# Two adaLN transformer layers with expert-mixture and local-attention feed-forward parts

A Trainium2 kernel in Tile, and a series of changes to it. Each change is traced through the code, then its result is given.

The kernel carries four sequences of 512 tokens through two modulated layers, with the 128 features on the partitions of `xT` and `zT`. The first layer runs causal attention with 16 heads in two passes: `maxima` finds each query's negated maximum, `shift` writes it into row `KA` of `qk`, and `outputs` recomputes the scores with keys on partitions and sums weights and values together. A dense evaluation of eight gated experts follows, then causal attention blended with a memory, then six blocks of windowed attention with a gated feed-forward. TensorE forms the matrix products in PSUM, ScalarE takes exponentials and copies, VectorE and GpSimd do the elementwise work. Every tile comes from a pool with a fixed number of slots per tag; a slot is reused when all accesses to its earlier tile are done, and the semaphores between engines are generated from the recorded reads and writes.

## The inputs

The reference program's inputs, by name, type and shape:

~~~text
L0_attn_x: float32 [4, 512, 128]
L0_attn_w_qkv: float32 [384, 128]
L0_attn_b_qkv: float32 [384]
L0_attn_w_out: float32 [128, 128]
L0_attn_b_out: float32 [128]
L0_ffn_Wg: float32 [128, 8]
L0_ffn_W1: float32 [8, 128, 256]
L0_ffn_b1: float32 [8, 256]
L0_ffn_W2: float32 [8, 256, 128]
L0_ffn_b2: float32 [8, 128]
L0_c: float32 [4, 128]
L0_wmod: float32 [128, 768]
L1_attn_Wq: float32 [128, 128]
L1_attn_Wk: float32 [128, 128]
L1_attn_Wv: float32 [128, 128]
L1_attn_Wo: float32 [128, 128]
L1_attn_bo: float32 [128]
L1_attn_betas: float32 [1, 4, 1, 1]
L1_attn_mem: float32 [4, 32, 32]
L1_attn_z: float32 [4, 32, 1]
L1_ffn_Wqkv: float32 [6, 128, 3072]
L1_ffn_q_scale: float32 [6, 64]
L1_ffn_k_scale: float32 [6, 64]
L1_ffn_Wo: float32 [6, 1024, 128]
L1_ffn_ln_g: float32 [6, 128]
L1_ffn_ln_b: float32 [6, 128]
L1_ffn_W1: float32 [6, 128, 682]
L1_ffn_b1: float32 [6, 682]
L1_ffn_W2: float32 [6, 341, 128]
L1_ffn_b2: float32 [6, 128]
L1_c: float32 [4, 128]
L1_wmod: float32 [128, 768]
~~~

## The kernel

This version passes the check below.

~~~python
from contextlib import ExitStack
import numpy as np
import concourse.bass as bass
import concourse.tile as tile
from concourse import mybir
from concourse._compat import with_exitstack
F32 = mybir.dt.float32
BF16 = mybir.dt.bfloat16
AF = mybir.ActivationFunctionType
ALU = mybir.AluOpType
AX = mybir.AxisListType
PSUM = bass.MemoryType.PSUM
B, S, D = 4, 512, 128
P = 128
NT = B * S
TB = S // P
H0, HD0 = 16, 8
KA = HD0 + 2
E, FH = 8, 256
H1, HD1 = 4, 32
DEPTH, HW, HDW, WIN = 6, 16, 64, 32
INNER = HW * HDW
NHP = HW // 2
DI = int(D * 4 * 2 / 3)
FCH = [(c * P, min(P, DI - c * P)) for c in range((DI + P - 1) // P)]
HALF = HDW // 2
GQ = 2 * WIN
GK = 3 * WIN
EPS = 1e-5
NEG = -1e30
@with_exitstack
def adaln_kernel(ctx: ExitStack, tc: tile.TileContext, a: dict):
    nc = tc.nc
    mm = nc.tensor.matmul
    tr = nc.tensor.transpose
    act = nc.scalar.activation
    vec, pool_e = nc.vector, nc.gpsimd
    const = ctx.enter_context(tc.tile_pool(name="const", bufs=1))
    state = ctx.enter_context(tc.tile_pool(name="state", bufs=1))
    ln = ctx.enter_context(tc.tile_pool(name="ln", bufs=2))
    def load(src, shape, name, pool=const, q=None, **kw):
        t = pool.tile(list(shape), F32, name=name, **kw)
        (q or nc.sync).dma_start(t, src)
        return t
    xT = [load(a["xT"][:, b * S : (b + 1) * S], [P, S], f"xT{b}", state) for b in range(B)]
    zT = [state.tile([P, S], F32, name=f"zT{b}") for b in range(B)]
    ident = load(a["ident"], [P, P], "ident")
    ident_b = const.tile([P, P], BF16, name="ident_b")
    vec.tensor_copy(ident_b, ident)
    cmask_b = const.tile([P, P], BF16, name="cmask_b")
    wmask_b = const.tile([P, 2, 4, GK], BF16, name="wmask_b")
    with tc.tile_pool(name="masks", bufs=1) as mp:
        vec.tensor_copy(cmask_b, load(a["cmask"], [P, P], "cmask_f", mp))
        pool_e.tensor_copy(wmask_b, load(a["wmask"], [P, 2, 4, GK], "wmask_f", mp))
    mean_w = const.tile([P, P], F32, name="mean_w")
    pool_e.memset(mean_w, 1.0 / D)
    ones_w = const.tile([P, P], F32, name="ones_w")
    pool_e.memset(ones_w, 1.0)
    mhalf = const.tile([P, 2 * HW], F32, name="mhalf")
    pool_e.memset(mhalf, -0.5)
    wls = [ctx.enter_context(tc.tile_pool(name="wl0", bufs=1))]
    early = ctx.enter_context(ExitStack())
    w0 = early.enter_context(tc.tile_pool(name="w0", bufs=1))
    wa = early.enter_context(tc.tile_pool(name="wa", bufs=1))
    conds = [
        (load(a[f"c{n}T"], [P, B], f"cT{n}", wa), load(a[f"wmod{n}"], [P, 6 * D], f"wmod{n}", wa))
        for n in range(2)
    ]
    wqk = load(a["wqk0"], [P, 2, 4, P], "wqk0", w0)
    bqk = load(a["bqk0"], [P, 2, 4], "bqk0", w0)
    pos = load(a["pos0"], [P, 2, S], "pos0", w0, nc.scalar)
    wv = load(a["wv0"], [P, D], "wv0", w0)
    bv = w0.tile([P, D], F32, name="bv0")
    nc.sync.dma_start(bv, a["bv0"].broadcast_to([P, D]))
    wo0 = load(a["wo0"], [P, D], "wo0", w0)
    bo0 = load(a["bo0"], [P, 1], "bo0", w0)
    wg = load(a["wg"], [P, E], "wg", wa)
    ew1 = load(a["ew1"], [P, E, FH], "ew1", wa)
    ew2 = load(a["ew2"], [P, E, 2, D], "ew2", wa, nc.scalar)
    eb1 = load(a["eb1"], [P, E, 2], "eb1", wa)
    eb2 = load(a["eb2"], [E, D], "eb2", wa)
    sel = load(a["sel"], [E, E, P], "sel", wa)
    low = wa.tile([P, E, E], F32, name="low")
    nc.sync.dma_start(low, a["low"].broadcast_to([P, E, E]))
    wqkv1 = load(a["wqkv1"], [P, 3, D], "wqkv1", wa)
    wo1 = load(a["wo1"], [P, D], "wo1", wa)
    bo1 = load(a["bo1"], [P, 1], "bo1", wa)
    gb = wa.tile([P, H1], F32, name="gb1")
    nc.sync.dma_start(gb, a["betas"].broadcast_to([P, H1]))
    mz = wa.tile([P, D + H1], F32, name="mz")
    pool_e.memset(mz, 0.0)
    for h in range(H1):
        r = slice(h * HD1, (h + 1) * HD1)
        nc.sync.dma_start(mz[r, h * HD1 : (h + 1) * HD1], a["mem"][h])
        nc.sync.dma_start(mz[r, D + h : D + h + 1], a["z"][h])
    def load_layer(l):
        wl = wls[l % 2]
        wqkv = load(a["Wqkv"][l], [P, 3 * INNER], "wqkv2", wl)
        wo = load(a["Wo"][l].rearrange("(h p) d -> p h d", p=P), [P, NHP, D], "wo2", wl)
        w1 = load(a["W1"][l], [P, 2 * DI], "w12", wl)
        w2 = wl.tile([P, len(FCH), D], F32, name="w22")
        for c, (r0, m) in enumerate(FCH):
            nc.sync.dma_start(w2[0:m, c, :], a["W2"][l, r0 : r0 + m, :])
        prm = load(a["prm"][l], [P, 9], "prm", wl)
        scl = wl.tile([P, 2, 2, HDW], F32, name="scl")
        for w, nm in enumerate(("q_scale", "k_scale")):
            row = a[nm][l : l + 1, :]
            nc.scalar.dma_start(scl[:, w, 0, :], row.broadcast_to([P, HDW]))
            nc.scalar.dma_start(scl[:, w, 1, 0:HALF], row[:, HALF:].broadcast_to([P, HALF]))
            nc.scalar.dma_start(scl[:, w, 1, HALF:], row[:, 0:HALF].broadcast_to([P, HALF]))
        return wqkv, wo, w1, w2, prm, scl
    layers = {0: load_layer(0)}
    rope = load(a["rope"], [P, 4, TB, HDW], "rope", const)
    def layernorm(src, ps, scale, bias, out):
        pm = ps.tile([P, S], F32, name="ln_ps", tag="small")
        mm(pm, mean_w, src, start=True, stop=True)
        xc = ln.tile([P, S], F32, name="ln_xc")
        vec.tensor_tensor(xc, src, pm, ALU.subtract)
        sq = ln.tile([P, S], F32, name="ln_sq")
        act(sq, xc, AF.Square)
        pv = ps.tile([P, S], F32, name="ln_ps", tag="small")
        for t in range(TB):
            mm(pv[:, t : t + 1], sq[:, t * P : (t + 1) * P], mean_w[:, 0:1], start=True, stop=True)
        rs = ln.tile([P, TB], F32, name="ln_rs")
        vec.tensor_scalar(rs, pv[:, 0:TB], EPS, None, ALU.add)
        rp = ln.tile([P, TB], F32, name="ln_rp")
        pool_e.tensor_tensor(rp, rs, mhalf[:, 0:TB], ALU.pow)
        dg = ln.tile([P, TB, P], F32, name="ln_dg")
        vec.tensor_tensor(
            dg,
            ident.unsqueeze(1).broadcast_to([P, TB, P]),
            rp.unsqueeze(2).broadcast_to([P, TB, P]),
            ALU.mult,
        )
        pb = ps.tile([P, S], F32, name="ln_ps", tag="small")
        mm(pb, ones_w, dg.rearrange("p t q -> p (t q)"), start=True, stop=True)
        xn = ln.tile([P, S], F32, name="ln_xn")
        vec.tensor_tensor(xn, xc, pb, ALU.mult)
        pool_e.tensor_scalar(out, xn, scale, bias, ALU.mult, ALU.add)
    def modulation(layer, ps):
        cT, wm = conds[layer]
        e = const.tile([P, B], F32, name=f"mod_e{layer}")
        act(e, cT, AF.Exp, scale=-1.0)
        vec.tensor_scalar(e, e, 1.0, None, ALU.add)
        vec.reciprocal(e, e)
        sl = const.tile([P, B], F32, name=f"mod_s{layer}")
        vec.tensor_tensor(sl, cT, e, ALU.mult)
        pm = ps.tile([P, S], F32, name="mod_ps", tag="small")
        for i in range(6):
            mm(pm[:, i * B : (i + 1) * B], wm[:, i * D : (i + 1) * D], sl, start=True, stop=True)
        mod = const.tile([P, 6, B], F32, name=f"mod{layer}")
        vec.tensor_copy(mod.rearrange("p s b -> p (s b)"), pm[:, 0 : 6 * B])
        for i in (1, 4):
            vec.tensor_scalar(mod[:, i, :], mod[:, i, :], 1.0, None, ALU.add)
        for i in (2, 5):
            g = mod[:, i, :]
            sg = const.tile([P, B], F32, name=f"mod_sg{layer}{i}")
            vec.tensor_scalar(sg, g, 0.0, 2.0, ALU.is_ge, ALU.mult)
            vec.tensor_scalar(sg, sg, -1.0, None, ALU.add)
            ab = const.tile([P, B], F32, name=f"mod_ab{layer}{i}")
            vec.scalar_tensor_tensor(ab, g, -1.0, g, ALU.mult, ALU.max)
            vec.tensor_scalar(ab, ab, 0.25, None, ALU.max)
            vec.tensor_tensor(g, sg, ab, ALU.mult)
        return mod
    def col(mod, i, b):
        return mod[:, i, b : b + 1]
    def pipeline(units, stages):
        last = max(lag for _, lag in stages)
        for i in range(len(units) + last):
            for f, lag in stages:
                if 0 <= i - lag < len(units):
                    f(units[i - lag])
    class Causal:
        def __init__(self, pools, qb, q, k, v, o, rs):
            self.ps_s, self.ps_t, self.work = pools
            self.qb, self.kl = qb, (qb + 1) * P
            self.q, self.k, self.v, self.o, self.rs = q, k, v, o, rs
        def scores(self):
            qb, kl = self.qb, self.kl
            s = self.ps_s.tile([P, S], F32, name="ca_s")
            mm(s[:, :kl], self.q, self.k[:, :kl], start=True, stop=False)
            mm(s[:, qb * P : kl], ident_b, cmask_b, start=False, stop=True)
            nm = self.work.tile([P, 1], F32, name="ca_nm", bufs=4)
            vec.reduce_max(nm, s[:, :kl], axis=AX.X, negate=True)
            self.p = self.work.tile([P, S], F32, name="ca_p", bufs=4)
            act(self.p[:, :kl], s[:, :kl], AF.Exp, bias=nm, accum_out=self.rs)
        def turn(self):
            kl = self.kl
            t = self.ps_t.tile([P, S], F32, name="ca_t")
            for kb in range(self.qb + 1):
                tr(t[:, kb * P : (kb + 1) * P], self.p[:, kb * P : (kb + 1) * P], ident)
            self.pt = self.work.tile([P, S], F32, name="ca_pt", bufs=3)
            vec.tensor_copy(self.pt[:, :kl], t[:, :kl])
        def values(self):
            for kb in range(self.qb + 1):
                mm(
                    self.o,
                    self.pt[:, kb * P : (kb + 1) * P],
                    self.v[:, kb, :],
                    start=(kb == 0),
                    stop=(kb == self.qb),
                )
    with ExitStack() as ph:
        io = ph.enter_context(tc.tile_pool(name="io0", bufs=2))
        work = ph.enter_context(tc.tile_pool(name="work0", bufs=2))
        ps = ph.enter_context(tc.tile_pool(name="ps0", bufs=1, space=PSUM))
        ps_s = ph.enter_context(tc.tile_pool(name="ps0s", bufs=3, space=PSUM))
        ps_o = ph.enter_context(tc.tile_pool(name="ps0o", bufs=1, space=PSUM))
        mod0 = modulation(0, ps)
        qks = (float(1.0 / np.sqrt(np.float32(HD0))), 1.0)
        bqs = w0.tile([P, 4], F32, name="bqs0")
        vec.tensor_scalar(bqs, bqk[:, 0, :], qks[0], None, ALU.mult)
        add = w0.tile([P, 2, 4, S], F32, name="add0")
        for w in range(2):
            for j in range(4):
                bc = bqs[:, j : j + 1] if w == 0 else bqk[:, 1, j : j + 1]
                pool_e.tensor_scalar(add[:, w, j, :], pos[:, w, :], bc, 1.0, ALU.add, ALU.mult)
        def project(b):
            hT = io.tile([P, S], F32, name="hT0")
            layernorm(xT[b], ps, col(mod0, 1, b), col(mod0, 0, b), hT)
            qk = io.tile([P, 2, 4, S], F32, name="qk0")
            for j in range(4):
                for w in range(2):
                    pp = ps.tile([P, S], F32, name="pp0", tag="small")
                    mm(pp, wqk[:, w, j, :], hT, start=True, stop=True)
                    vec.scalar_tensor_tensor(
                        qk[:, w, j, :], pp, qks[w], add[:, w, j, :], ALU.mult, ALU.add
                    )
            pv = ps.tile([P, S], F32, name="pv0", tag="small")
            for t in range(TB):
                mm(pv[:, t * P : (t + 1) * P], hT[:, t * P : (t + 1) * P], wv, start=True, stop=True)
            v = io.tile([P, TB, H0 + 3, HD0 + 1], F32, name="v0")
            pool_e.memset(v[:, :, H0:, :], 0.0)
            pool_e.memset(v[:, :, 0:H0, HD0 : HD0 + 1], 1.0)
            for t in range(TB):
                vec.tensor_tensor(
                    v[:, t, 0:H0, 0:HD0],
                    pv[:, t * P : (t + 1) * P].rearrange("p (h d) -> p h d", h=H0),
                    bv.rearrange("p (h d) -> p h d", h=H0),
                    ALU.add,
                )
            v = v.rearrange("p t h d -> p t (h d)")
            return qk, v
        proj, peak, sums = {}, {}, {}
        def maxima(unit):
            b, j = unit
            if b not in proj:
                proj[b] = project(b)
            qk = proj[b][0]
            nm = work.tile([P, 4, TB], F32, name="nm0", bufs=3)
            for qb in range(TB):
                kl = (qb + 1) * P
                for gp in range(2):
                    s = ps_s.tile([P, 2, S], F32, name="s0", tag="s")
                    for x in range(2):
                        r = slice(32 * (2 * gp + x), 32 * (2 * gp + x) + 32)
                        mm(s[:, x, :kl], qk[r, 0, j, qb * P : kl], qk[r, 1, j, :kl], start=True, stop=False)
                    for x in range(2):
                        mm(s[:, x, qb * P : kl], ident_b, cmask_b, start=False, stop=True)
                    vec.reduce_max(nm[:, 2 * gp : 2 * gp + 2, qb], s[:, :, :kl], axis=AX.X, negate=True)
            peak[unit] = nm
        def shift(unit):
            b, j = unit
            pt = ps.tile([P, S], F32, name="nt0", tag="small")
            tr(pt[0 : 4 * TB, 0:P], peak.pop(unit).rearrange("p g t -> p (g t)"), ident)
            nt = work.tile([4 * TB, P], F32, name="ntS", bufs=2)
            vec.tensor_copy(nt, pt[0 : 4 * TB, 0:P])
            qk = proj[b][0]
            for g in range(4):
                nc.sync.dma_start(
                    qk[32 * g + KA : 32 * g + KA + 1, 0, j, :].rearrange("p (t q) -> p t q", t=TB),
                    nt[g * TB : (g + 1) * TB, :],
                )
        def outputs(unit):
            b, j = unit
            qk, v = proj[b]
            o = ps_o.tile([P, S], F32, name="o0")
            for kb in range(TB):
                k0 = kb * P
                n = S - k0
                for gp in range(2):
                    s = ps_s.tile([P, 2, S], F32, name="s0", tag="s")
                    for x in range(2):
                        r = slice(32 * (2 * gp + x), 32 * (2 * gp + x) + 32)
                        mm(s[:, x, :n], qk[r, 1, j, k0 : k0 + P], qk[r, 0, j, k0:], start=True, stop=False)
                    for x in range(2):
                        mm(s[:, x, 0:P], cmask_b, ident_b, start=False, stop=True)
                    p = work.tile([P, 2, S], F32, name="p0", bufs=3)
                    act(p[:, :, :n], s[:, :, :n], AF.Exp)
                    for x in range(2):
                        g = 2 * gp + x
                        mm(
                            o[32 * g : 32 * g + 32, k0:],
                            v[:, kb, (4 * g + j) * (HD0 + 1) : (4 * g + j) * (HD0 + 1) + 32],
                            p[:, x, :n],
                            start=(kb == 0),
                            stop=(kb == TB - 1),
                            skip_group_check=True,
                        )
            oS = work.tile([P, S], F32, name="oS0", bufs=4)
            vec.tensor_copy(oS, o)
            sums[unit] = oS
            if j == 3:
                merge(b)
        def merge(b):
            os_ = [sums.pop((b, j)) for j in range(4)]
            oT = work.tile([P, S], F32, name="oT0", bufs=1)
            for t in range(TB):
                ts = slice(t * P, (t + 1) * P)
                pt = ps.tile([P, 4, P], F32, name="ot0", tag="small")
                for j in range(4):
                    tr(pt[:, j, :], os_[j][:, ts], ident)
                pg = pt.rearrange("p j (g e) -> p g j e", g=4)
                rr = work.tile([P, 4, 4, 1], F32, name="rr0")
                vec.reciprocal(rr, pg[:, :, :, HD0 : HD0 + 1])
                on = work.tile([P, 4, 4, HD0], F32, name="on0")
                vec.tensor_tensor(on, pg[:, :, :, 0:HD0], rr.broadcast_to([P, 4, 4, HD0]), ALU.mult)
                to = ps.tile([P, S], F32, name="to0", tag="small")
                tr(to[:, 0:P], on.rearrange("p g j d -> p (g j d)"), ident)
                nc.scalar.copy(oT[:, ts], to[:, 0:P])
            py = ps.tile([P, S], F32, name="py0", tag="small")
            mm(py, wo0, oT, start=True, stop=True)
            y = io.tile([P, S], F32, name="y0", bufs=1)
            vec.tensor_scalar(y, py, bo0, col(mod0, 2, b), ALU.add, ALU.mult)
            pool_e.tensor_tensor(xT[b], xT[b], y, ALU.add)
        pipeline(
            [(b, j) for b in range(B) for j in range(4)],
            [(maxima, 0), (shift, 0), (outputs, 2)],
        )
    with ExitStack() as ph:
        io = ph.enter_context(tc.tile_pool(name="io0f", bufs=2))
        work = ph.enter_context(tc.tile_pool(name="work0f", bufs=3))
        ps = ph.enter_context(tc.tile_pool(name="ps0f", bufs=2, space=PSUM))
        ps_h = ph.enter_context(tc.tile_pool(name="ps0h", bufs=2, space=PSUM))
        ps_b = ph.enter_context(tc.tile_pool(name="ps0b", bufs=2, space=PSUM))
        ps_o = ph.enter_context(tc.tile_pool(name="ps0fo", bufs=2, space=PSUM))
        for b in range(B):
            hT = io.tile([P, S], F32, name="hT0f")
            layernorm(xT[b], ps, col(mod0, 4, b), col(mod0, 3, b), hT)
            pl = ps.tile([P, S], F32, name="pl", tag="small")
            for t in range(TB):
                mm(pl[:, t * E : (t + 1) * E], hT[:, t * P : (t + 1) * P], wg, start=True, stop=True)
            pl3 = pl[:, 0 : TB * E].rearrange("p (t e) -> p t e", t=TB)
            nm = work.tile([P, TB], F32, name="r_nm")
            vec.reduce_max(nm, pl3, axis=AX.X, negate=True)
            ex = work.tile([P, TB, E], F32, name="r_ex")
            vec.tensor_tensor(ex, pl3, nm.unsqueeze(2).broadcast_to([P, TB, E]), ALU.add)
            act(ex, ex, AF.Exp)
            rank = work.tile([P, TB * E], F32, name="r_rank")
            cmp = work.tile([P, TB, E, E], F32, name="r_cmp")
            eq = work.tile([P, TB, E, E], F32, name="r_eq")
            for t in range(TB):
                other = ex[:, t, :].unsqueeze(1).broadcast_to([P, E, E])
                own = ex[:, t, :].unsqueeze(2).broadcast_to([P, E, E])
                vec.tensor_tensor(cmp[:, t], other, own, ALU.is_gt)
                vec.tensor_tensor(eq[:, t], other, own, ALU.is_equal)
                vec.tensor_tensor(eq[:, t], eq[:, t], low, ALU.mult)
            cf = cmp.rearrange("p t e f -> p (t e f)")
            vec.tensor_tensor(cf, cf, eq.rearrange("p t e f -> p (t e f)"), ALU.add)
            vec.reduce_sum(rank, cmp.rearrange("p t e f -> p (t e) f"), axis=AX.X)
            exf = ex.rearrange("p t e -> p (t e)")
            vec.scalar_tensor_tensor(exf, rank, 1.5, exf, ALU.is_lt, ALU.mult)
            sm = work.tile([P, TB], F32, name="r_sm")
            vec.reduce_sum(sm, ex, axis=AX.X)
            vec.reciprocal(sm, sm)
            vec.tensor_tensor(ex, ex, sm.unsqueeze(2).broadcast_to([P, TB, E]), ALU.mult)
            pt = ps.tile([P, S], F32, name="r_pt", tag="small")
            for t in range(TB):
                tr(pt[0:E, t * P : (t + 1) * P], ex[:, t, :], ident)
            sT = io.tile([E, S], F32, name="sT")
            nc.scalar.copy(sT, pt[0:E, :])
            po = ps_o.tile([P, S], F32, name="po")
            mm(po, eb2, sT, start=True, stop=False)
            for e in range(E):
                pb = ps_b.tile([P, S], F32, name="pb")
                mm(pb, sel[:, e, :], sT, start=True, stop=True)
                for c in range(2):
                    p1 = ps_h.tile([P, S], F32, name="p1")
                    mm(p1, ew1[:, e, c * P : (c + 1) * P], hT, start=True, stop=True)
                    h1 = work.tile([P, S], F32, name="h1")
                    act(h1, p1, AF.Relu, bias=eb1[:, e, c : c + 1])
                    hs = work.tile([P, S], F32, name="hs")
                    vec.tensor_tensor(hs, h1, pb, ALU.mult)
                    mm(po, ew2[:, e, c, :], hs, start=False, stop=(e == E - 1 and c == 1))
            vec.scalar_tensor_tensor(xT[b], po, col(mod0, 5, b), xT[b], ALU.mult, ALU.add)
    with ExitStack() as ph:
        io = ph.enter_context(tc.tile_pool(name="io1", bufs=2))
        work = ph.enter_context(tc.tile_pool(name="work1", bufs=2))
        ps = ph.enter_context(tc.tile_pool(name="ps1", bufs=1, space=PSUM))
        ps_s = ph.enter_context(tc.tile_pool(name="ps1s", bufs=2, space=PSUM))
        ps_t = ph.enter_context(tc.tile_pool(name="ps1t", bufs=2, space=PSUM))
        ps_o = ph.enter_context(tc.tile_pool(name="ps1o", bufs=2, space=PSUM))
        mod1 = modulation(1, ps)
        g1 = wa.tile([P, H1], F32, name="g1")
        act(g1, gb, AF.Exp, scale=-1.0)
        vec.tensor_scalar(g1, g1, 1.0, None, ALU.add)
        vec.reciprocal(g1, g1)
        g1c = wa.tile([P, H1], F32, name="g1c")
        vec.tensor_scalar(g1c, g1, -1.0, 1.0, ALU.mult, ALU.add)
        def project(b):
            hT = io.tile([P, S], F32, name="hT1")
            layernorm(xT[b], ps, col(mod1, 1, b), col(mod1, 0, b), hT)
            qk = io.tile([P, 2, S], F32, name="qk1")
            for w in range(2):
                pp = ps.tile([P, S], F32, name="pp1", tag="small")
                mm(pp, wqkv1[:, w, :], hT, start=True, stop=True)
                nc.scalar.copy(qk[:, w, :], pp)
            pv = ps.tile([P, S], F32, name="pv1", tag="small")
            for t in range(TB):
                ts = slice(t * P, (t + 1) * P)
                mm(pv[:, ts], hT[:, ts], wqkv1[:, 2, :], start=True, stop=True)
            v = io.tile([P, TB, D], F32, name="v1")
            vec.tensor_copy(v.rearrange("p t d -> p (t d)"), pv)
            sq = io.tile([P, S], F32, name="sq1")
            vec.tensor_scalar(sq, qk[:, 0, :], 0.0, None, ALU.min)
            act(sq, sq, AF.Exp)
            vec.scalar_tensor_tensor(sq, qk[:, 0, :], 0.0, sq, ALU.max, ALU.add)
            return qk, v, io.tile([P, S], F32, name="oT1"), sq
        def merge(b, qb, o, rs, oT, sq):
            pm = ps_o.tile([P, D + H1], F32, name="pm1", bufs=1)
            mm(pm, sq[:, qb * P : (qb + 1) * P], mz, start=True, stop=True)
            ra = work.tile([P, H1], F32, name="ra1")
            vec.reciprocal(ra, rs)
            vec.tensor_tensor(ra, ra, g1c, ALU.mult)
            rm = work.tile([P, H1], F32, name="rm1")
            vec.tensor_scalar(rm, pm[:, D : D + H1], 1e-6, None, ALU.add)
            vec.reciprocal(rm, rm)
            vec.tensor_tensor(rm, rm, g1, ALU.mult)
            oa = work.tile([P, H1, HD1], F32, name="oa1")
            vec.tensor_tensor(
                oa,
                o.rearrange("p (h d) -> p h d", h=H1),
                ra.unsqueeze(2).broadcast_to([P, H1, HD1]),
                ALU.mult,
            )
            om = work.tile([P, H1, HD1], F32, name="om1")
            vec.tensor_tensor(
                om,
                pm[:, 0:D].rearrange("p (h d) -> p h d", h=H1),
                rm.unsqueeze(2).broadcast_to([P, H1, HD1]),
                ALU.mult,
            )
            vec.tensor_tensor(oa, oa, om, ALU.add)
            to = ps_t.tile([P, S], F32, name="ca_t")
            tr(to[:, 0:P], oa.rearrange("p h d -> p (h d)"), ident)
            nc.scalar.copy(oT[:, qb * P : (qb + 1) * P], to[:, 0:P])
            if qb == TB - 1:
                py = ps.tile([P, S], F32, name="py1", tag="small")
                mm(py, wo1, oT, start=True, stop=True)
                y = io.tile([P, S], F32, name="y1")
                vec.tensor_scalar(y, py, bo1, col(mod1, 2, b), ALU.add, ALU.mult)
                pool_e.tensor_tensor(xT[b], xT[b], y, ALU.add)
                layernorm(xT[b], ps, col(mod1, 4, b), col(mod1, 3, b), zT[b])
        proj, outs = {0: project(0)}, {}
        def head1(unit):
            b, qb, h = unit
            if h == 0:
                outs[b, qb] = (
                    ps_o.tile([P, D], F32, name="o1"),
                    work.tile([P, H1], F32, name="rs1", bufs=3),
                )
                if qb == TB - 1 and b + 1 < B:
                    proj[b + 1] = project(b + 1)
            qk, v = proj[b][:2]
            o, rs = outs[b, qb]
            r = slice(h * HD1, (h + 1) * HD1)
            heads[unit] = Causal(
                (ps_s, ps_t, work),
                qb,
                qk[r, 0, qb * P : (qb + 1) * P],
                qk[r, 1, :],
                v[:, :, r],
                o[:, r],
                rs[:, h : h + 1],
            )
            heads[unit].scores()
        def tail1(unit):
            b, qb, h = unit
            heads.pop(unit).values()
            if h == H1 - 1:
                merge(b, qb, *outs.pop((b, qb)), *proj[b][2:])
        heads = {}
        pipeline(
            [(b, qb, h) for b in range(B) for qb in range(TB) for h in range(H1)],
            [(head1, 0), (lambda unit: heads[unit].turn(), 2), (tail1, 3)],
        )
    early.close()
    with ExitStack() as ph:
        wls.append(ph.enter_context(tc.tile_pool(name="wl1", bufs=1)))
        qkp = ph.enter_context(tc.tile_pool(name="qkp", bufs=2))
        ktp = ph.enter_context(tc.tile_pool(name="ktp", bufs=3))
        work = ph.enter_context(tc.tile_pool(name="work2", bufs=2))
        att = ph.enter_context(tc.tile_pool(name="att", bufs=3))
        ps_a = ph.enter_context(tc.tile_pool(name="ps2a", bufs=2, space=PSUM))
        ps = ph.enter_context(tc.tile_pool(name="ps2", bufs=2, space=PSUM))
        ps_t = ph.enter_context(tc.tile_pool(name="ps2t", bufs=2, space=PSUM))
        for l in range(DEPTH):
            wqkv, wo, w1, w2, prm, scl = layers.pop(l)
            if l + 1 < DEPTH:
                layers[l + 1] = load_layer(l + 1)
            rt = wls[l % 2].tile([P, 4, TB, HDW], F32, name="rt")
            for k in range(4):
                pool_e.tensor_tensor(
                    rt[:, k],
                    rope[:, k],
                    scl[:, k // 2, k % 2, :].unsqueeze(1).broadcast_to([P, TB, HDW]),
                    ALU.mult,
                )
            blocks = [(b, t) for b in range(B) for t in range(TB)]
            live, units = {}, {}
            def rotate(n, w):
                b, t = blocks[n]
                if w == 0:
                    d = live[n] = {"qr": [None, None]}
                    if t == 0:
                        xs = work.tile([P, WIN + S], F32, name="xs", tag="xs")
                        pool_e.memset(xs[:, 0 : WIN + 1], 0.0)
                        nc.scalar.copy(xs[0:64, WIN:], zT[b][0:64, :])
                        nc.scalar.copy(xs[64:P, WIN + 1 :], zT[b][64:P, 0 : S - 1])
                        d["xs"] = xs
                        d["oT"] = [work.tile([P, 4, S], F32, name="oT2", bufs=3) for _ in range(2)]
                    else:
                        d["xs"], d["oT"] = live[n - 1]["xs"], live[n - 1]["oT"]
                    d["ss"] = att.tile([P, 2 * HW], F32, name="ss")
                    d["rn"] = att.tile([P, 2 * HW], F32, name="rn")
                d = live[n]
                hs = slice(w * HW, (w + 1) * HW)
                ss, rn = d["ss"][:, hs], d["rn"][:, hs]
                lhs = d["xs"][:, WIN + t * P : WIN + (t + 1) * P]
                pq = ps_a.tile([P, 2, S], F32, name="pq", tag="pa")
                for c in range(2):
                    c0 = w * INNER + c * S
                    mm(pq[:, c, :], lhs, wqkv[:, c0 : c0 + S], start=True, stop=True)
                pqh = pq.rearrange("p c (h d) -> p (c h) d", d=HDW)
                t2 = work.tile([P, HW, HDW], F32, name="t2")
                act(t2, pqh, AF.Square)
                vec.reduce_sum(ss, t2, axis=AX.X)
                vec.tensor_scalar(ss, ss, 1e-24, None, ALU.max)
                pool_e.tensor_tensor(rn, ss, mhalf[:, hs], ALU.pow)
                qn = work.tile([P, HW, HDW], F32, name="qn")
                vec.tensor_tensor(qn, pqh, rn.unsqueeze(2).broadcast_to([P, HW, HDW]), ALU.mult)
                t1 = work.tile([P, HW, HDW], F32, name="t1")
                vec.tensor_tensor(
                    t1, qn, rt[:, 2 * w, t, :].unsqueeze(1).broadcast_to([P, HW, HDW]), ALU.mult
                )
                for lo, hi in ((0, HALF), (HALF, 0)):
                    pool_e.tensor_tensor(
                        t2[:, :, lo : lo + HALF],
                        qn[:, :, hi : hi + HALF],
                        rt[:, 2 * w + 1, t, lo : lo + HALF].unsqueeze(1).broadcast_to([P, HW, HALF]),
                        ALU.mult,
                    )
                pool_e.tensor_tensor(t1, t1, t2, ALU.add)
                d["qr"][w] = t1.rearrange("p h d -> p (h d)")
            def turn_qk(n):
                d = live[n]
                qT = qkp.tile([P, NHP, P], F32, name="qT")
                kT = ktp.tile([P, NHP, WIN + P], F32, name="kT")
                if blocks[n][1] == 0:
                    pool_e.memset(kT[:, :, 0:WIN], 0.0)
                else:
                    nc.scalar.copy(kT[:, :, 0:WIN], live[n - 1]["kT"][:, :, P : P + WIN])
                for w, dst in ((0, qT), (1, kT[:, :, WIN:])):
                    for u in range(2):
                        pt = ps_t.tile([P, 4, P], F32, name="pt2", tag="pt")
                        for x in range(4):
                            hp = 4 * u + x
                            tr(pt[:, x, :], d["qr"][w][:, hp * P : (hp + 1) * P], ident)
                        nc.scalar.copy(dst[:, 4 * u : 4 * u + 4, :], pt)
                d["qT"], d["kT"], d["v"] = qT, kT, [None, None]
            def project_v(n, g):
                d = live[n]
                k0 = blocks[n][1] * P + g * GQ
                pv = ps_a.tile([P, 2, S], F32, name="pv2", tag="pa")
                for c in range(2):
                    c0 = 2 * INNER + c * S
                    mm(pv[0:GK, c, :], d["xs"][:, k0 : k0 + GK], wqkv[:, c0 : c0 + S], start=True, stop=True)
                v = att.tile([GK, INNER], F32, name="v2", bufs=2)
                nc.scalar.copy(v, pv[0:GK].rearrange("p c n -> p (c n)"))
                d["v"][g] = v
            def local_scores(unit):
                n, g, u = unit
                if g == 0 and u == 0:
                    turn_qk(n)
                    if n + 1 < len(blocks):
                        rotate(n + 1, 0)
                if g == 1 and u == 0 and n + 1 < len(blocks):
                    rotate(n + 1, 1)
                d, q0 = live[n], g * GQ
                first = 1 if blocks[n][1] == 0 and g == 0 else 0
                s = ps.tile([P, 4, GK], F32, name="s2", tag="small")
                mm(s, ident_b, wmask_b[:, first], start=True, stop=False, skip_group_check=True)
                for x in range(4):
                    for h2 in range(2):
                        r = slice(64 * h2, 64 * h2 + 64)
                        mm(
                            s[r, x, :],
                            d["qT"][r, 4 * u + x, q0 : q0 + GQ],
                            d["kT"][r, 4 * u + x, q0 : q0 + GK],
                            start=False,
                            stop=(x == 3),
                            skip_group_check=True,
                        )
                nm = att.tile([P, 4], F32, name="nm2")
                vec.reduce_max(nm, s, axis=AX.X, negate=True)
                p = att.tile([P, 4, GK], F32, name="p2")
                sm = att.tile([P, 4], F32, name="sm2")
                for x in range(4):
                    act(p[:, x, :], s[:, x, :], AF.Exp, bias=nm[:, x : x + 1], accum_out=sm[:, x : x + 1])
                vec.reciprocal(sm, sm)
                vec.tensor_tensor(p, p, sm.unsqueeze(2).broadcast_to([P, 4, GK]), ALU.mult)
                units[unit] = p
            def local_turn(unit):
                n, g, u = unit
                if u == 0:
                    project_v(n, g)
                p = units[unit]
                pp = ps_t.tile([P, 4, P], F32, name="pp2", tag="pt")
                for x in range(4):
                    tr(pp[0:GK, x, :], p[:, x, :], ident)
                pT = att.tile([GK, 4, P], F32, name="pT2")
                vec.tensor_copy(pT, pp[0:GK])
                units[unit] = pT
            def local_values(unit):
                n, g, u = unit
                d, pT = live[n], units.pop(unit)
                b, t = blocks[n]
                k0 = t * P + g * GQ
                po = ps_t.tile([P, 4, GQ], F32, name="po2", tag="pt")
                for x in range(4):
                    for h2 in range(2):
                        h0 = (2 * (4 * u + x) + h2) * HDW
                        mm(
                            po[64 * h2 : 64 * h2 + 64, x, :],
                            d["v"][g][:, h0 : h0 + HDW],
                            pT[:, x, 64 * h2 : 64 * h2 + 64],
                            start=True,
                            stop=True,
                        )
                vec.tensor_copy(d["oT"][u][:, :, k0 : k0 + GQ], po)
                if t == TB - 1 and g == 1 and u == 1:
                    py = ps.tile([P, S], F32, name="py2", tag="small")
                    for hp in range(NHP):
                        mm(
                            py,
                            wo[:, hp, :],
                            d["oT"][hp // 4][:, hp % 4, :],
                            start=(hp == 0),
                            stop=(hp == NHP - 1),
                        )
                    vec.tensor_tensor(zT[b], zT[b], py, ALU.add)
            rotate(0, 0)
            rotate(0, 1)
            pipeline(
                [(n, g, u) for n in range(len(blocks)) for g in range(2) for u in range(2)],
                [(local_scores, 0), (local_turn, 1), (local_values, 2)],
            )
            def normed(b):
                xs = work.tile([P, S], F32, name="xsf", tag="xs")
                pool_e.memset(xs[64:P, 0:1], 0.0)
                nc.scalar.copy(xs[0:64, :], zT[b][0:64, :])
                nc.scalar.copy(xs[64:P, 1:], zT[b][64:P, 0 : S - 1])
                xn = work.tile([P, S], F32, name="xnf")
                layernorm(xs, ps, prm[:, 6:7], prm[:, 7:8], xn)
                live[b] = xn
            def feed(b):
                xn = live[b]
                py = ps_t.tile([P, S], F32, name="pyf", tag="pt")
                for c, (r0, m) in enumerate(FCH):
                    ph1 = ps_a.tile([P, 2, S], F32, name="phf", tag="pa")
                    for w in range(2):
                        mm(ph1[0:m, w, :], w1[:, w * DI + r0 : w * DI + r0 + m], xn, start=True, stop=True)
                    ge = work.tile([P, S], F32, name="ge")
                    act(ge[0:m], ph1[0:m, 1, :], AF.Gelu, bias=prm[0:m, 3 + c : 4 + c])
                    vec.scalar_tensor_tensor(
                        ge[0:m], ph1[0:m, 0, :], prm[0:m, c : c + 1], ge[0:m], ALU.add, ALU.mult
                    )
                    mm(py, w2[0:m, c, :], ge[0:m], start=(c == 0), stop=(c == len(FCH) - 1))
                vec.scalar_tensor_tensor(zT[b], py, prm[:, 8:9], zT[b], ALU.add, ALU.add)
            pipeline(list(range(B)), [(normed, 0), (feed, 1)])
        for b in range(B):
            vec.scalar_tensor_tensor(xT[b], zT[b], col(mod1, 5, b), xT[b], ALU.mult, ALU.add)
            nc.sync.dma_start(a["outT"][:, b * S : (b + 1) * S], xT[b])
def _constants():
    f = np.float32
    i, j = np.arange(P)[:, None], np.arange(P)[None, :]
    cmask = np.where(j <= i, 0.0, NEG).astype(f)
    q, k = (np.arange(P) % GQ)[:, None], np.arange(GK)[None, :]
    band = (q <= k) & (k <= q + WIN)
    wm = np.stack([np.where(band, 0.0, NEG), np.where(band & (k >= WIN), 0.0, NEG)], 1)
    wmask = np.broadcast_to(wm[:, :, None, :], (P, 2, 4, GK)).astype(f)
    pos = np.zeros((P, 2, S), f)
    t = np.arange(S, dtype=f)
    for g in range(4):
        pos[32 * g + HD0, 0], pos[32 * g + HD0 + 1, 0] = 1.0, -t
        pos[32 * g + HD0, 1], pos[32 * g + HD0 + 1, 1] = t, 1.0
        pos[32 * g + KA, 1] = 1.0
    sel = np.zeros((E, E, P), f)
    sel[np.arange(E), np.arange(E)] = 1.0
    low = (np.arange(E)[None, :] < np.arange(E)[:, None]).astype(f)[None]
    half = np.arange(0, HDW, 2, dtype=f)
    inv_freq = (f(1.0) / f(10000.0) ** (half / f(HDW))).astype(f)
    fr = (t[:, None] * inv_freq[None, :]).astype(f)
    fr = np.concatenate([fr, fr], -1)
    base = ((half + f(0.4 * HDW)) / f(1.4 * HDW)).astype(f)
    power = ((t - f(S // 2)) / f(WIN // 2)).astype(f)
    sc = (base[None, :] ** power[:, None]).astype(f)
    sc = np.concatenate([sc, sc], -1)
    sign = np.where(np.arange(HDW) < HDW // 2, f(-1.0), f(1.0))
    tabs = [np.cos(fr) * sc * f(8.0), np.sin(fr) * sign * sc * f(8.0), np.cos(fr) / sc, np.sin(fr) * sign / sc]
    rope = np.stack([x.astype(f).reshape(TB, P, HDW).transpose(1, 0, 2) for x in tabs], 1)
    return {"ident": np.eye(P, dtype=f), "cmask": cmask, "wmask": wmask, "pos0": pos, "sel": sel, "low": low, "rope": rope}
def _layout(i):
    f = np.float32
    o = _constants()
    o["xT"] = i["L0_attn_x"].reshape(NT, D).T
    for n in range(2):
        o[f"c{n}T"] = i[f"L{n}_c"].T
        o[f"wmod{n}"] = i[f"L{n}_wmod"]
    w, bq = i["L0_attn_w_qkv"], i["L0_attn_b_qkv"]
    wqk, bqk = np.zeros((D, 2, 4, P), f), np.zeros((P, 2, 4), f)
    for x in range(2):
        for h in range(H0):
            g, j = divmod(h, 4)
            r = slice(x * D + h * HD0, x * D + (h + 1) * HD0)
            wqk[:, x, j, 32 * g : 32 * g + HD0] = w[r].T
            bqk[32 * g : 32 * g + HD0, x, j] = bq[r]
    o["wqk0"], o["bqk0"] = wqk, bqk
    o["wv0"], o["bv0"] = w[2 * D :].T, bq[None, 2 * D :]
    o["wo0"], o["bo0"] = i["L0_attn_w_out"].T, i["L0_attn_b_out"][:, None]
    o["wg"] = i["L0_ffn_Wg"]
    o["ew1"] = i["L0_ffn_W1"].transpose(1, 0, 2)
    o["ew2"] = i["L0_ffn_W2"].reshape(E, 2, P, D).transpose(2, 0, 1, 3)
    o["eb1"] = i["L0_ffn_b1"].reshape(E, 2, P).transpose(2, 0, 1)
    o["eb2"] = i["L0_ffn_b2"]
    o["wqkv1"] = np.stack([i[f"L1_attn_W{x}"].T for x in "qkv"], 1)
    o["wo1"], o["bo1"] = i["L1_attn_Wo"].T, i["L1_attn_bo"][:, None]
    o["betas"], o["mem"], o["z"] = i["L1_attn_betas"].reshape(1, H1), i["L1_attn_mem"], i["L1_attn_z"]
    for n in ("Wqkv", "q_scale", "k_scale", "Wo", "W1", "W2"):
        o[n] = i[f"L1_ffn_{n}"]
    prm = np.zeros((DEPTH, P, 9), f)
    for c, (r0, m) in enumerate(FCH):
        prm[:, :m, c] = i["L1_ffn_b1"][:, r0 : r0 + m]
        prm[:, :m, 3 + c] = i["L1_ffn_b1"][:, DI + r0 : DI + r0 + m]
    prm[:, :, 6], prm[:, :, 7], prm[:, :, 8] = i["L1_ffn_ln_g"], i["L1_ffn_ln_b"], i["L1_ffn_b2"]
    o["prm"] = prm
    return {k: np.ascontiguousarray(v) for k, v in o.items()}
def kernel(**inputs):
    import concourse.bacc as bacc
    from concourse.bass_utils import run_bass_kernel_spmd
    arrays = _layout({k: np.asarray(v) for k, v in inputs.items()})
    nc = bacc.Bacc("TRN2", target_bir_lowering=False, num_devices=1)
    args = {
        k: nc.dram_tensor(f"in_{k}_dram", v.shape, mybir.dt.from_np(v.dtype), kind="ExternalInput").ap()
        for k, v in arrays.items()
    }
    args["outT"] = nc.dram_tensor("out_0_dram", (D, NT), F32, kind="ExternalOutput").ap()
    with tile.TileContext(nc) as tc:
        adaln_kernel(tc, args)
    r = run_bass_kernel_spmd(nc, [{f"in_{k}_dram": v for k, v in arrays.items()}], core_ids=[0])
    return np.ascontiguousarray(r.results[0]["out_0_dram"].T).reshape(B, S, D)
~~~

## The check

Each version is built for the chip and then run in the instruction-level simulator with its race detector on. The run must end, and the outputs must be finite and agree with the reference within bounds. A version can fail by a data race (a PSUM bank conflict among them), a semaphore race, a deadlock, NaN or inf, wrong values, a read of memory that it has not written, or a refusal by the build. The simulator fills memory that was never written with NaN and refuses most reads of bytes that still belong to an earlier tile. Tile gives a tile its slot at its first write; tiles of one tag take their slots in the order in which the code first writes them, while other ready work may be reordered; a deadlock over slots is found when the kernel is built.

## Change 1, to the kernel above

~~~diff
--- before.py
+++ after.py
@@ -282,11 +282,18 @@
                     s = ps_s.tile([P, 2, S], F32, name="s0", tag="s")
                     for x in range(2):
                         r = slice(32 * (2 * gp + x), 32 * (2 * gp + x) + 32)
-                        mm(s[:, x, :n], qk[r, 1, j, k0 : k0 + P], qk[r, 0, j, k0:], start=True, stop=False)
-                    for x in range(2):
-                        mm(s[:, x, 0:P], cmask_b, ident_b, start=False, stop=True)
+                        mm(s[:, x, :n], qk[r, 1, j, k0 : k0 + P], qk[r, 0, j, k0:], start=True, stop=True)
                     p = work.tile([P, 2, S], F32, name="p0", bufs=3)
                     act(p[:, :, :n], s[:, :, :n], AF.Exp)
+                    pool_e.affine_select(
+                        p[:, :, 0:P],
+                        p[:, :, 0:P],
+                        pattern=[[0, 2], [1, P]],
+                        compare_op=ALU.is_ge,
+                        fill=0.0,
+                        base=0,
+                        channel_multiplier=-1,
+                    )
                     for x in range(2):
                         g = 2 * gp + x
                         mm(
~~~

The change drops the `cmask_b` matmul from the score groups in `outputs` and instead applies the causal mask after the exponential, with an `affine_select` on `p[:, :, 0:P]`. Two things are to be checked: whether the `affine_select` predicate keeps exactly the entries with query at or after key in both halves of `p`, and whether every unmasked exponential above the diagonal is replaced by a finite zero before the matmul into `o`.

Keys lie on the partitions of `s` and queries along its columns, because `qk[r, 1, j, k0 : k0 + P]` is the stationary operand. With `pattern=[[0, 2], [1, P]]`, `base=0` and `channel_multiplier=-1` the predicate is column minus partition, the same in both halves. `ALU.is_ge` therefore keeps exactly query at or after key.

Rows `HD0` and `HD0 + 1` of `qk` add the key index minus the query index to each score. Row `KA` adds the negated maximum, which `maxima` took under `cmask_b`, over allowed keys only. Above the diagonal the index difference reaches +127, and an fp32 exponential overflows past 88.7. Differences from 89 to 127 cover 780 entries per half; at the corner the score of eight normalised products would have to lie 38 below the row's maximum to stay finite.

So `act(p[:, :, :n], s[:, :, :n], AF.Exp)` writes inf into `p`. `affine_select` overwrites those entries with 0.0 only afterwards. On a chip the inf would not reach `o`, but the check fails a version that produces it.

Verdict: it produces NaN or inf.

Result: the version produced NaN or inf.

~~~text
NonfiniteError: dt.float32@s0_471_set:[[1024, 128], [1, 1024]]_acted has 1495 nonfinite elements, 1.140594482421875%
~~~

## Change 2, to the kernel above

~~~diff
--- before.py
+++ after.py
@@ -58,7 +58,7 @@
     pool_e.memset(ones_w, 1.0)
     mhalf = const.tile([P, 2 * HW], F32, name="mhalf")
     pool_e.memset(mhalf, -0.5)
-    wls = [ctx.enter_context(tc.tile_pool(name="wl0", bufs=1))]
+    wl = ctx.enter_context(tc.tile_pool(name="wl", bufs=2))
     early = ctx.enter_context(ExitStack())
     w0 = early.enter_context(tc.tile_pool(name="w0", bufs=1))
     wa = early.enter_context(tc.tile_pool(name="wa", bufs=1))
@@ -94,7 +94,6 @@
         nc.sync.dma_start(mz[r, h * HD1 : (h + 1) * HD1], a["mem"][h])
         nc.sync.dma_start(mz[r, D + h : D + h + 1], a["z"][h])
     def load_layer(l):
-        wl = wls[l % 2]
         wqkv = load(a["Wqkv"][l], [P, 3 * INNER], "wqkv2", wl)
         wo = load(a["Wo"][l].rearrange("(h p) d -> p h d", p=P), [P, NHP, D], "wo2", wl)
         w1 = load(a["W1"][l], [P, 2 * DI], "w12", wl)
@@ -282,11 +281,18 @@
                     s = ps_s.tile([P, 2, S], F32, name="s0", tag="s")
                     for x in range(2):
                         r = slice(32 * (2 * gp + x), 32 * (2 * gp + x) + 32)
-                        mm(s[:, x, :n], qk[r, 1, j, k0 : k0 + P], qk[r, 0, j, k0:], start=True, stop=False)
-                    for x in range(2):
-                        mm(s[:, x, 0:P], cmask_b, ident_b, start=False, stop=True)
+                        mm(s[:, x, :n], qk[r, 1, j, k0 : k0 + P], qk[r, 0, j, k0:], start=True, stop=True)
                     p = work.tile([P, 2, S], F32, name="p0", bufs=3)
                     act(p[:, :, :n], s[:, :, :n], AF.Exp)
+                    pool_e.affine_select(
+                        p[:, :, 0:P],
+                        p[:, :, 0:P],
+                        pattern=[[0, 2], [1, P]],
+                        compare_op=ALU.is_ge,
+                        fill=0.0,
+                        base=0,
+                        channel_multiplier=-1,
+                    )
                     for x in range(2):
                         g = 2 * gp + x
                         mm(
@@ -486,7 +492,6 @@
         )
     early.close()
     with ExitStack() as ph:
-        wls.append(ph.enter_context(tc.tile_pool(name="wl1", bufs=1)))
         qkp = ph.enter_context(tc.tile_pool(name="qkp", bufs=2))
         ktp = ph.enter_context(tc.tile_pool(name="ktp", bufs=3))
         work = ph.enter_context(tc.tile_pool(name="work2", bufs=2))
@@ -498,7 +503,7 @@
             wqkv, wo, w1, w2, prm, scl = layers.pop(l)
             if l + 1 < DEPTH:
                 layers[l + 1] = load_layer(l + 1)
-            rt = wls[l % 2].tile([P, 4, TB, HDW], F32, name="rt")
+            rt = wl.tile([P, 4, TB, HDW], F32, name="rt")
             for k in range(4):
                 pool_e.tensor_tensor(
                     rt[:, k],
~~~

The change replaces the two single-buffer layer-weight pools with one two-buffer pool `wl` opened at the start, and moves the causal mask in `outputs` to an `affine_select` after the exponential. Two things are to be checked: whether both `wl` buffers fit in SBUF beside `w0`, `wa`, `io0` and `work0`, and whether the select leaves only finite, causally allowed weights in `p`.

`wl` is opened before `w0` and stays open to the end, and each buffer holds `wqkv2` 12 KiB, `wo2` 4, `rt` 4, `w12` 2.7, `w22` 1.5, `scl` 1 and a small `prm`: 25.25 KiB per partition. Two buffers are 50.5. Beside them stand `const` with 8.2, `state` 16, `ln` 16.1, `w0` 25.6 (16 of it `add0`) and `wa` 29.6. `io0` holds two slots each of `hT0` 2, `qk0` 16 and `v0` 2.7, plus one `y0`: 43.4. The sum is 189.3 KiB.

About 208 KiB are usable, so less than 19 remain. `work0` asks for 3 × 4 for `p0`, 4 × 2 for `oS0`, 2 for `oT0` and over 2 for `nm0`, `ntS`, `rr0` and `on0`, above 24 in all. It does not fit, and the build refuses it.

The select keeps column at or above partition, which is causal. But `AF.Exp` before it sees index differences up to +127 unmasked and overflows past 88.7. This second fault needs a run, which the refused build never reaches.

Verdict: the build refuses it.

Result: the version was refused by the build.

~~~text
ValueError: Not enough space for pool "work0" with 24.3125 kb per partition, max_allocated=0 in MemoryType.SB. There was 18.5 kb per partition left
  Pool allocated at kernel.py:204
  line 764, in kernel: adaln_kernel(tc, args)
~~~

## Change 3, to the kernel above

~~~diff
--- before.py
+++ after.py
@@ -297,14 +297,14 @@
                             stop=(kb == TB - 1),
                             skip_group_check=True,
                         )
-            oS = work.tile([P, S], F32, name="oS0", bufs=4)
+            oS = work.tile([P, S], F32, name="oS0", bufs=5)
             vec.tensor_copy(oS, o)
             sums[unit] = oS
             if j == 3:
                 merge(b)
         def merge(b):
             os_ = [sums.pop((b, j)) for j in range(4)]
-            oT = work.tile([P, S], F32, name="oT0", bufs=1)
+            oT = work.tile([P, S], F32, name="oT0")
             for t in range(TB):
                 ts = slice(t * P, (t + 1) * P)
                 pt = ps.tile([P, 4, P], F32, name="ot0", tag="small")
~~~

The change gives `oS0` five slots in place of four, and lets `oT0` take the two slots that `work0` has by default. Two things are to be checked: whether the added slots fit in SBUF beside the other pools open in that phase, and whether each `oS` held in `sums` keeps its slot until the transposes in `merge` have read it.

Before `work0` the open pools take, per partition, `const` 8.2 KiB, `state` 16, `ln` 16.1, `wl0` 25.25, `w0` 25.6, `wa` 29.6 and `io0` 43.4, together 164.1. `work0` now holds `p0` at 3 × 4, `oS0` at 5 × 2, `oT0` at 2 × 2 and 2.3 for `nm0`, `ntS`, `rr0` and `on0`: 28.3. The total of 192.4 lies below the 208 KiB usable by the Trainium skill, page "SBUF — State Buffer". The pool closes with its phase, so later phases see nothing of it.

Each `oS` is written by `vec.tensor_copy(oS, o)` and read by four transposes, `tr(pt[:, j, :], os_[j][:, ts], ident)`, one per `t`. Its slot is released only after all of them. The four units of one `b` fill four slots; the first of the next `b` takes the fifth, and the second waits for a release.

`merge(b)` stands in the code before both of those writes. Of the `oS` tiles it needs only its own four, and the slots of its other tiles wait only for accesses that the code places earlier, so that release always comes. `oT` is likewise held until `mm(py, wo0, oT, start=True, stop=True)` has read it.

Verdict: it passes the check.

Result: the version passed the check.

## Change 4, to the kernel above

~~~diff
--- before.py
+++ after.py
@@ -205,7 +205,8 @@
         work = ph.enter_context(tc.tile_pool(name="work0", bufs=2))
         ps = ph.enter_context(tc.tile_pool(name="ps0", bufs=1, space=PSUM))
         ps_s = ph.enter_context(tc.tile_pool(name="ps0s", bufs=3, space=PSUM))
-        ps_o = ph.enter_context(tc.tile_pool(name="ps0o", bufs=1, space=PSUM))
+        ps_t = ph.enter_context(tc.tile_pool(name="ps0t", bufs=2, space=PSUM))
+        ps_o = ph.enter_context(tc.tile_pool(name="ps0o", bufs=2, space=PSUM))
         mod0 = modulation(0, ps)
         qks = (float(1.0 / np.sqrt(np.float32(HD0))), 1.0)
         bqs = w0.tile([P, 4], F32, name="bqs0")
~~~

The change opens a two-buffer PSUM pool `ps_t` in the first attention phase and raises `ps_o` there from one buffer to two. Two things are to be checked: whether `ps_t`, from which that phase draws no tile, takes no PSUM bank, and whether the tiles of `ps`, `ps_s` and `ps_o` together fit in the eight banks.

In the first attention phase `project`, `maxima`, `shift`, `outputs` and `merge` draw PSUM tiles from `ps`, `ps_s` and `ps_o`, and `modulation(0, ps)` and `layernorm` from `ps`. Slots belong to the tags of a pool's tiles, and no `tile` call names `ps_t` here; the third phase opens a pool of its own under that name. With no tag there is nothing to multiply by `bufs=2`, so this `ps_t` takes no bank.

The Trainium skill, page "PSUM — Partial Sum Buffer", gives eight banks of 2 KiB per partition. All tiles of `ps` share the tag `small`, and each is at most 512 fp32 values, so with `bufs=1` the pool takes one bank. `s0` is `[P, 2, S]`, 4 KiB or two banks, and `ps_s` has three slots of it: six banks. That leaves 8 − 1 − 6 = 1.

`o0` is `[P, S]`, one bank, and `ps_o` now asks for two slots, so two banks. The three pools together need nine. `ps_o` is opened last and cannot be placed, so the build refuses the kernel.

Verdict: the build refuses it.

Result: the version was refused by the build.

~~~text
ValueError: Not enough space for pool "ps0o" with 4 kb per partition, max_allocated=0 in MemoryType.PSUM. There was 1 banks left
  Pool allocated at kernel.py:209
  line 760, in kernel: adaln_kernel(tc, args)
~~~

## Change 5, to the kernel above

~~~diff
--- before.py
+++ after.py
@@ -694,7 +694,6 @@
     for g in range(4):
         pos[32 * g + HD0, 0], pos[32 * g + HD0 + 1, 0] = 1.0, -t
         pos[32 * g + HD0, 1], pos[32 * g + HD0 + 1, 1] = t, 1.0
-        pos[32 * g + KA, 1] = 1.0
     sel = np.zeros((E, E, P), f)
     sel[np.arange(E), np.arange(E)] = 1.0
     low = (np.arange(E)[None, :] < np.arange(E)[:, None]).astype(f)[None]
~~~

The change removes from `_constants` the line that sets row `KA` of the key half of `pos0` to one in each group. Two things are to be checked: whether the exponentials in `outputs` stay finite, with nonzero sums, under whatever weight row `KA` of `qk` then gives the negated maxima, and whether the division in `merge` cancels any resulting difference in scale.

The columns of `wqk0` and the entries of `bqk0` for row `KA` are zero, so the key half of that row is now 0 throughout. `shift` still writes the negated maxima into the query half; they are finite, because every causal row contains its diagonal, and finite times 0 adds 0. The exponent in `outputs` is then the content score plus key index minus query index. `cmask_b` still puts -1e30 on every later key that is scored, so the index term is never positive where the score counts.

Overflow past 88.7 would need the eight products in a score, before the division by the root of eight, to average 31, far beyond projections of layer-normalised columns by weights of ordinary size. Each query's sum contains its own key with index term 0, and with such weights that key's content score is nowhere near low enough to underflow, so the sum is nonzero.

Dropping the maximum multiplies every weight of one query by the same factor. Column `HD0` of `v` is 1.0, so row `HD0` of each group in `o` sums the same `p` that the value rows use. `vec.reciprocal(rr, pg[:, :, :, HD0 : HD0 + 1])` and the multiplication after it cancel that factor.

Verdict: it passes the check.

Result: the version passed the check.
